# A change to a kernel

A Trainium2 kernel in raw Bass. Each change is traced through the code before it is run; then its result is given, and at the end why.

## The inputs

From the reference program:

~~~python
kernel_name = 'mk_gps_d2_gnn_r8_571f91'
~~~

The reference program's inputs, by name, type and shape:

~~~text
x: float32 [6250, 256]
src: int32 [206250]
dst: int32 [206250]
L0_gnn_Wq: float32 [256, 256]
L0_gnn_bq: float32 [256]
L0_gnn_Wk: float32 [256, 256]
L0_gnn_bk: float32 [256]
L0_gnn_Wv: float32 [256, 256]
L0_gnn_bv: float32 [256]
L0_gnn_Wo: float32 [256, 256]
L0_gnn_bo: float32 [256]
L0_mix_W_qkv: float32 [256, 768]
L0_mix_b_qkv: float32 [768]
L0_mix_W_out: float32 [256, 256]
L0_mix_b_out: float32 [256]
L0_ffn_W1: float32 [256, 1024]
L0_ffn_b1: float32 [1024]
L0_ffn_Wg: float32 [1024, 8]
L0_ffn_bg: float32 [8]
L0_ffn_Wd: float32 [8, 1024, 256]
L0_ffn_bd: float32 [8, 256]
L1_gnn_W_left: float32 [512, 256]
L1_gnn_b_left: float32 [256]
L1_gnn_W_right: float32 [256, 256]
L1_mix_Wq: float32 [256, 256]
L1_mix_bq: float32 [256]
L1_mix_Wk: float32 [256, 256]
L1_mix_bk: float32 [256]
L1_mix_Wv: float32 [256, 256]
L1_mix_bv: float32 [256]
L1_mix_Wfc: float32 [256, 256]
L1_mix_bfc: float32 [256]
L1_ffn_W_gat: float32 [256, 16]
L1_ffn_att_src: float32 [4, 4]
L1_ffn_att_dst: float32 [4, 4]
L1_ffn_b_gat: float32 [16]
L1_ffn_ln_gamma: float32 [16]
L1_ffn_ln_beta: float32 [16]
L1_ffn_W1: float32 [4, 256, 512]
L1_ffn_b1: float32 [4, 512]
L1_ffn_W2: float32 [4, 512, 256]
L1_ffn_b2: float32 [4, 256]
L1_ffn_edge_index: int32 [2, 131072]
~~~

## The kernel

This version passes the check below. Parts that the changes do not touch are left out, as marked.

~~~python
from contextlib import ExitStack
import numpy as np
import concourse.bass as bass
from concourse import mybir
ALU = mybir.AluOpType
ACT = mybir.ActivationFunctionType
F32 = mybir.dt.float32
BF16 = mybir.dt.bfloat16
I32 = mybir.dt.int32
AX = mybir.AxisListType
P = 128
N = 6250
C = 256
NT = 50
NP = NT * P
# ... lines 16 to 19 left out
def wait_reg(eng, sem, value):
    eng.wait_ge(sem, value)
    if not isinstance(value, int):
        eng.nop(nofuse=True)
def after(eng, sem, t):
    wait_reg(eng, sem, t + 1 + PRIME)
def after_dma(eng, sem, t, per=1):
    wait_reg(eng, sem, (t + 1 + PRIME) * (16 * per))
def loaded(eng, sem, t, s, per=1, slots=2):
    wait_reg(eng, sem, (t - s) * (16 * per // slots) + 16 * per)
class Chain:
    def __init__(self, eng, sem, per):
        self.eng, self.sem, self.per = eng, sem, per
    def start_once(self):
        self.base, self.k = 0, 0
    def start(self, t):
        self.base, self.k = t * self.per, 0
    def __call__(self, ins):
        self.k += 1
        ins.then_inc(self.sem, 1)
        wait_reg(self.eng, self.sem, self.base + self.k)
    def end(self):
        assert self.k == self.per, (self.k, self.per)
def skewed(eng, head, tail, n=NT):
# ... lines 44 to 52 left out
def two_ahead(eng, head, tail, n=NT):
# ... lines 54 to 62 left out
def ring(eng, body, n=NT, slots=2, first=0):
    with eng.Fori(first // slots, n // slots) as j:
        for s in range(slots):
            body(slots * j + s, s)
def semaphores(nc, c, before="", after=""):
    held = []
    def sem(name):
        held.append(nc.alloc_semaphore(before + name + after))
        return held[-1]
# ... lines 72 to 80 left out
def row_of(ap):
    return ap.rearrange("(a n) -> a n", a=1)
def prime(sp, sems, dma_sems=()):
    for s in sems:
        sp.sem_inc(s, PRIME)
    for s, per in dma_sems:
        sp.sem_inc(s, 16 * PRIME * per)
def constants(nc, k, x):
    with ExitStack() as c:
# ... lines 90 to 93 left out
        sem = semaphores(nc, c)
        s_set, s_copied, s_iota, s_mask = (sem(n) for n in ("const_set", "x_copied", "const_iota", "const_mask"))
        block = c.enter_context(nc.Block())
        @block.gpsimd
        def _(pool):
            pool.memset(zeros[:], 0.0).then_inc(s_set, 1)
            pool.memset(k.ident[:], 0.0).then_inc(s_set, 1)
            pool.memset(k.ones[:], 1.0).then_inc(s_set, 1)
# ... lines 102 to 112 left out
            pool.iota(node[:], [[P, NT]], 0, 1).then_inc(s_iota, 1)
            pool.iota(itmp[:], [[1, P]], 0, 0).then_inc(s_iota, 1)
            pool.iota(ipart[:], [[1, 1]], 0, 1).then_inc(s_iota, 1)
            pool.wait_ge(s_set, 10)
        @block.vector
        def _(dve):
            dve.wait_ge(s_iota, 3)
            dve.tensor_scalar(k.valid[:], node[:], float(N), None, ALU.is_lt).then_inc(s_mask, 1)
            dve.tensor_copy(k.nodef[:], node[:]).then_inc(s_mask, 1)
            dve.tensor_copy(k.iota[:], itmp[:]).then_inc(s_mask, 1)
            dve.tensor_copy(k.part[:], ipart[:]).then_inc(s_mask, 1)
            dve.wait_ge(s_mask, 4)
        @block.sync
        def _(sp):
            sp.dma_start(k.XP[0:N, :], x).then_inc(s_copied, 16)
            sp.wait_ge(s_set, 1)
            tail = NP - N
            sp.dma_start(k.XP[N:N + P, :], zeros[:]).then_inc(s_copied, 16)
            sp.dma_start(k.XP[N + P:NP, :], zeros[0:tail - P, :]).then_inc(s_copied, 16)
            sp.wait_ge(s_copied, 48)
def layernorm_dve(dve, link, xt, xn, st, mv, ve, rstd, var_ready, rstd_ready, xn_done, t, wait_xn_free):
    link(dve.bn_stats(st[:], xt))
    link(dve.bn_aggr(mv[:], st[:]))
    dve.tensor_scalar(ve[:], mv[:, 1:2], LN_EPS, None, ALU.add).then_inc(var_ready, 1)
    wait_xn_free()
# ... lines 138 to 143 stand in the diff
        sb = lambda name, shape, dt=F32: c.enter_context(nc.sbuf_tensor(name, shape, dt))
        sem = semaphores(nc, c)
        wcat = sb("wcat", [P, KC, W3])
        bcat = sb("bcat", [P, W3])
        wout = sb("wout", [P, KC, C])
# ... lines 149 to 170 left out
        psT = c.enter_context(nc.psum_tensor("psT", [P, KC, P], F32))
        psP = c.enter_context(nc.psum_tensor("psP", [P, 3, 512], F32))
        psK = c.enter_context(nc.psum_tensor("psK", [P, KC, C], F32))
        psN = c.enter_context(nc.psum_tensor("psN", [P, 512], F32))
        psM = c.enter_context(nc.psum_tensor("psM", [P, KC, C], F32))
# ... lines 176 to 180 left out
                                                         ("mean_done", "sq_done", "q4_done", "k2_done", "k4_done"))
        q2_done, acc_done = sem("q2_done"), sem("acc_done")
        stored_q, stored_kv, stored_m = sem("stored_q"), sem("stored_kv"), sem("stored_m")
        ln_step, mix_step, act_step = sem("ln_step"), sem("mix_step"), sem("act_step")
        kvT_sb, norm_sb, root_done, kvw_ps, fin = (sem(n) for n in
# ... lines 186 to 195 stand in the diff
                sp.dma_start(wcat[:, :, o:o + n], src.rearrange("(a p) n -> p a n", p=P)).then_inc(w_in, 16)
            for src, o, n in [(w["L0_gnn_bq"], 0, C), (w["L0_gnn_bk"], C, C), (w["L0_gnn_bv"], 2 * C, C),
# ... lines 198 to 203 stand in the diff
                sp.dma_start(rows(k.KV, t), allp[:, C:3 * C]).then_inc(stored_kv, 16)
                sp.dma_start(rows(k.MV, t)[:, C:2 * C], allp[:, 5 * C:6 * C]).then_inc(stored_m, 16)
# ... lines 206 to 216 stand in the diff
                after(pool, var_ready, t)
                pool.tensor_tensor(rstd[:], ve[:], k.neghalf[:], ALU.pow).then_inc(rstd_ready, 1)
            def tail(t, s):
                after(pool, sq_done, t)
                pool.tensor_tensor(q4[:], q4s[:], k.half[:], ALU.pow).then_inc(q4_done, 1)
            skewed(pool, head, tail)
            pool.wait_ge(norm_sb, 1)
            pool.tensor_tensor(cr[:], cn[:], k.half[:].to_broadcast([P, KC]), ALU.pow).then_inc(root_done, 1)
        @block.vector
        def _(dve):
            ln = Chain(dve, ln_step, 2)
            mix = Chain(dve, mix_step, 6)
            def head(t, s):
                ln.start(t)
                loaded(dve, x_in[s], t, s)
                layernorm_dve(dve, ln, xt[:, s, :], xn[:], st, mv, ve, rstd, var_ready, rstd_ready, xn_done,
                              t, lambda: after(dve, xT_ps, t - 1))
                ln.end()
            def tail(t, s):
                mix.start(t)
                after_dma(dve, stored_q, t - 1)
                after_dma(dve, stored_kv, t - 1)
                after_dma(dve, stored_m, t - 1, 2)
# ... lines 240 to 248 left out
                dve.tensor_scalar(k2[:], sq[:, 1, :], r2[:, 1:2], k.valid[:, bass.ds(t, 1)], ALU.mult, ALU.mult)\
                    .then_inc(k2_done, 1)
                after(dve, q4_done, t)
                mix(dve.tensor_scalar(qn[:], q4[:], r2[:, 0:1], 1e-12, ALU.mult, ALU.max))
                mix(dve.reciprocal(qr[:], qn[:]))
                mix(dve.tensor_scalar(qn[:], qr[:], r2[:, 0:1], None, ALU.mult))
                dve.tensor_scalar(q2[:], sq[:, 0, :], qn[:, 0:1], None, ALU.mult).then_inc(q2_done, 1)
# ... lines 256 to 263 stand in the diff
            dve.wait_ge(kvw_ps, 1)
            dve.wait_ge(root_done, 1)
            dve.tensor_scalar(cn[:], cr[:], 1e-12, float(np.sqrt(N)), ALU.max, ALU.mult).then_inc(fin, 1)
            dve.wait_ge(fin, 1)
# ... lines 268 to 273 left out
        def _(act):
            step = Chain(act, act_step, 2)
            def head(t, s):
                after(act, xT_ps, t)
                after(act, proj_done, t - 1)
                act.activation(xT[:], psT[:], ACT.Copy).then_inc(xT_sb, 1)
            def tail(t, s):
                step.start(t)
                after(act, mean_done, t)
                after(act, q2_done, t - 1)
                step(act.activation(sq[:, 0, :], allp[:, 3 * C:4 * C], ACT.Square, bias=nmean[:, 0:1], accum_out=s2[:, 0:1]))
# ... lines 285 to 293 left out
        def _(pe):
            pe.wait_ge(w_in, 16 * 9)
            def head(t, s):
# ... lines 297 to 308 left out
            def tail(t, s):
                after(pe, k4_done, t)
                after(pe, k2_done, t)
                for a in range(KC):
                    pe.matmul(psK[:, a, :], allp[:, 5 * C + a * P:5 * C + (a + 1) * P], k2[:],
                              start=False, stop=False, skip_group_check=True)
                for a in range(KC):
                    last = pe.matmul(psN[:, a:a + 1], k4[:, a * P:(a + 1) * P], k.ones[:, 0:1],
                                     start=False, stop=False, skip_group_check=True)
# ... lines 318 to 324 stand in the diff
                    last = pe.matmul(psM[:, a, :], kvT[:, d, a * P:(a + 1) * P], wout[:, d, :],
                                     start=(d == 0), stop=(d == KC - 1))
            last.then_inc(kvw_ps, 1)
class MixOutput:
    def __init__(self, nc, k, w, c, sem):
        self.k, self.w = k, w
        sb = lambda name, shape, dt=F32: c.enter_context(nc.sbuf_tensor("a_" + name, shape, dt))
# ... lines 332 to 335 left out
        self.psT = c.enter_context(nc.psum_tensor("a_psT", [P, 4, P], F32))
        self.psO = c.enter_context(nc.psum_tensor("a_psO", [P, 512], F32))
# ... lines 338 to 340 left out
    def primed(self):
        return [self.ps_T, self.sb_T, self.ps_O, self.xb_done, self.out_done]
# ... lines 343 to 347 left out
    def load(self, sp, t):
        after(sp, self.ps_T, t - 1)
        after_dma(sp, self.stored, t - 1)
        sp.dma_start(self.mvt[:], rows(self.k.MV, t)).then_inc(self.t_in, 16)
        sp.dma_start(self.xt[:], rows(self.k.XP, t)).then_inc(self.t_in, 16)
# ... lines 353 to 355 left out
    def dve_start(self, dve):
        dve.wait_ge(self.w_in, 48)
        dve.tensor_tensor(self.bias[:], self.bias[:], self.bias2[:], ALU.add).then_inc(self.bias_done, 1)
        dve.wait_ge(self.bias_done, 1)
    def dve_step(self, dve, t):
        loaded(dve, self.t_in, t, 0, per=2, slots=1)
        dve.tensor_tensor(self.xt[:], self.xt[:], self.bias[:], ALU.add).then_inc(self.xb_done, 1)
        after(dve, self.xb_done, t)
        after(dve, self.ps_O, t)
        dve.tensor_tensor(self.xt[:], self.xt[:], self.psO[:, 0:C], ALU.add).then_inc(self.out_done, 1)
# ... lines 366 to 369 left out
    def pe_step(self, pe, t):
# ... lines 371 to 374 left out
        last.then_inc(self.ps_T, 1)
        after(pe, self.sb_T, t)
        after(pe, self.out_done, t - 1)
        for a in range(4):
# ... lines 379 to 456 stand in the diff
        sem = semaphores(nc, c, after=tag)
        incl, tot, end, pos = sb("incl", [P, nt]), sb("tot", [P, nt]), sb("end", [P, nt]), sb("pos", [P, nt])
        lane, tmp, tmp2 = sb("lane", [P, nt]), sb("tmp", [P, nt]), sb("tmp2", [P, nt])
        starts = sb("starts", [P, P])
        onesr = sb("onesr", [P, nt])
        cmp = sb("cmp", [P, nt, P])
        psA = c.enter_context(nc.psum_tensor("psA" + tag, [P, 512], F32))
        psB = c.enter_context(nc.psum_tensor("psB" + tag, [P, 512], F32))
        summed, step = sem("summed"), sem("rank_step")
        block = c.enter_context(nc.Block())
        @block.tensor
        def _(pe):
            pe.matmul(psA[:, 0:nt], k.ones[:], cnt, start=True, stop=True)
            pe.matmul(psB[:, 0:nt], k.upper[:], cnt, start=True, stop=True).then_inc(summed, 1)
        @block.vector
        def _(dve):
            link = Chain(dve, step, None)
# ... lines 474 to 494 left out
def edge_attention(nc, k, w):
    scale = float(DK) ** -0.5
    D1, S1 = DK + 1, BLK + 1
    with ExitStack() as c:
        sb = lambda name, shape, dt=F32: c.enter_context(nc.sbuf_tensor(name, shape, dt))
        sem = semaphores(nc, c)
# ... lines 501 to 516 left out
        set_done, dve_step, d_done, pv_done, a_done, s_done = (sem("e_" + n) for n in (
# ... lines 518 to 521 left out
        block = c.enter_context(nc.Block())
        pairs = NBA // 2
        def paired(eng, pair, n=pairs):
# ... lines 525 to 531 left out
        def _(sp):
# ... lines 533 to 535 left out
            def fetch(b, s):
                after(sp, pv_done, b - 2)
                sp.dma_start(idx[:, s, 0, :], src_l[:, bass.ds(b * BLK, BLK)]).then_inc(idx_in[s], 16)
                sp.dma_start(idx[:, s, 1, :], dst_l[:, bass.ds(b * BLK, BLK)]).then_inc(idx_in[s], 16)
            def store(b, s):
                after(sp, o_done, b)
                sp.dma_start(pt[:, bass.ds(b * BLK, BLK), :], O[:]).then_inc(stored, 16)
            def pair(j, tile):
                if tile:
                    mix.load(sp, j)
                for s in range(2):
                    fetch(2 * j + 2 + s, s)
                    store(2 * j + s, s)
                if tile:
                    mix.store(sp, j)
# ... lines 551 to 569 left out
        def _(dve):
            dve.memset(bias[:], -BIG).then_inc(set_done, 1)
            dve.memset(M[:], -BIG).then_inc(set_done, 1)
            dve.memset(CX[:], 0.0).then_inc(set_done, 1)
            dve.memset(A[:], 0.0).then_inc(set_done, 1)
            dve.wait_ge(set_done, 4)
            step = Chain(dve, dve_step, 8)
            mix.dve_start(dve)
            def body(b, s):
# ... lines 579 to 596 left out
                dve.tensor_tensor(PV[:, 0:DK, :, 1:S1], kv[:, s, :, C:2 * C].rearrange("p j (d h) -> p d h j", h=HEADS),
                                  E[:, 0].unsqueeze(1).to_broadcast([P, DK, HEADS, BLK]), ALU.mult).then_inc(pv_done, 1)
# ... lines 599 to 604 left out
            def pair(j, tile):
                body(2 * j, 0)
                body(2 * j + 1, 1)
                if tile:
                    mix.dve_step(dve, j)
            paired(dve, pair)
        @block.scalar
        def _(act):
            act.wait_ge(set_done, 4)
            def body(b, s):
# ... lines 615 to 623 left out
                act.activation(O[:, :, D1 * HEADS:], M[:, :, 1:S1].rearrange("p h j -> p j h"), ACT.Copy).then_inc(o_done, 1)
            def pair(j, tile):
                body(2 * j, 0)
                if tile:
                    mix.act_step(act, j)
                body(2 * j + 1, 1)
            paired(act, pair)
        @block.tensor
        def _(pe):
            pe.wait_ge(mix.w_in, 48)
            with pe.Fori(0, NT) as j:
                mix.pe_step(pe, j)
def join_lanes(nc, k, table, length, last_node, first_node, H, D1, scale, incoming, tag):
    W = (D1 + 1) * H if H else D1
    with ExitStack() as c:
        sb = lambda name, shape, dt=F32: c.enter_context(nc.sbuf_tensor(name + tag, shape, dt))
        sem = semaphores(nc, c, after=tag)
# ... lines 641 to 644 left out
        ps = c.enter_context(nc.psum_tensor("j_ps" + tag, [P, 512], F32))
        psW = c.enter_context(nc.psum_tensor("j_psW" + tag, [P, 512], F32))
        psV = c.enter_context(nc.psum_tensor("j_psV" + tag, [P, 512], F32))
        ends_in, step, exp_done, spread, turned, joined, stored, pool_set = (sem("j_" + n) for n in (
            "ends_in", "step", "exp_done", "spread", "turned", "joined", "stored", "pool_set"))
        diag_done, wt_done, x_done, wm_done, inc_done = (sem("j_" + n) for n in ("diag_done", "wt_done", "x_done", "wm_done", "inc_done"))
        block = c.enter_context(nc.Block())
        heads = max(H, 1)
        @block.sync
        def _(sp):
            sp.dma_start(ends[:], table.rearrange("(p i) f -> p i f", i=length)[:, length - 1, :]).then_inc(ends_in, 16)
            sp.wait_ge(pool_set, 2 if H else 1)
            sp.dma_start(incoming[P:P + 1, :], none[:]).then_inc(stored, 16)
            sp.wait_ge(inc_done, heads)
            sp.dma_start(incoming[0:P, :], inc[:]).then_inc(stored, 16)
            sp.wait_ge(stored, 32)
        @block.gpsimd
        def _(pool):
            pool.memset(none[:], 0.0).then_inc(pool_set, 1)
            if H:
                pool.wait_ge(pool_set, 1)
                pool.memset(none[:, D1 * H:], -BIG).then_inc(pool_set, 1)
# ... lines 667 to 697 left out
        def _(act):
            if H:
                for h in range(H):
                    act.wait_ge(x_done, h + 1)
                    act.activation(X[:], X[:], ACT.Exp, scale=scale).then_inc(exp_done, 1)
        @block.tensor
        def _(pe):
            pe.wait_ge(diag_done, 1)
            pe.matmul(ps[:, 0:P], k.ones[:], diag[:], start=True, stop=True).then_inc(spread, 1)
            for h in range(heads):
                if H:
                    pe.wait_ge(diag_done, h + 2)
                    pe.matmul(ps[:, 0:P], k.ones[:], diag[:], start=True, stop=True).then_inc(spread, 1)
# ... lines 711 to 717 left out
def attention_output(nc, k, w):
# ... lines 719 to 721 left out
    with ExitStack() as c:
        sb = lambda name, shape, dt=F32: c.enter_context(nc.sbuf_tensor(name, shape, dt))
        sem = semaphores(nc, c)
# ... lines 725 to 742 left out
        idx_done, step, d_done, e_done, att_done, ps_T, sb_T, ps_O, out_done, stored = (
            sem("b_" + n) for n in ("idx_done", "step", "d_done", "e_done", "att_done", "ps_T", "sb_T", "ps_O",
                                    "out_done", "stored"))
        block = c.enter_context(nc.Block())
        @block.sync
        def _(sp):
            prime(sp, [idx_done, d_done, e_done, att_done, ps_T, sb_T, ps_O, out_done], [(stored, 1)])
            sp.dma_start(wo[:], w["L0_gnn_Wo"].rearrange("(a p) n -> p a n", p=P)).then_inc(w_in, 16)
            def load(t, s):
                after(sp, out_done, t - 2)
                sp.dma_start(xm[:, s, :], rows(k.X1M, t)).then_inc(x_in[s], 16)
# ... lines 754 to 759 left out
        def _(pool):
            def gather(t, s):
                after(pool, idx_done, t)
                after(pool, att_done, t - 2)
                for g, (tab, width) in enumerate(((k.PT, W), (k.INC, W))):
                    pool.indirect_dma_start(r[:, s, g, :], None, tab,
                                            bass.IndirectOffsetOnAxis(ap=idx[:, s, g:g + 1], axis=0)).then_inc(r_in[s], 16)
            ring(pool, gather)
        @block.vector
        def _(dve):
            ch = Chain(dve, step, 5)
            def index(t, s):
# ... lines 772 to 774 left out
                dve.tensor_copy(idx[:, s, 1:2], k.inc_i[:, bass.ds(t, 1)]).then_inc(idx_done, 1)
            def body(t, s):
# ... lines 777 to 780 left out
                dve.tensor_tensor(D[:], m, Mx[:].unsqueeze(1).to_broadcast([P, 2, HEADS]), ALU.subtract).then_inc(d_done, 1)
# ... lines 782 to 789 left out
                dve.tensor_tensor(att[:].rearrange("p (d h) -> p d h", h=HEADS), U[:, 0:DK],
                                  rz[:].unsqueeze(1).to_broadcast([P, DK, HEADS]), ALU.mult).then_inc(att_done, 1)
# ... lines 792 to 810 left out
        def _(act):
            def body(t, s):
                after(act, d_done, t)
                act.activation(E[:], D[:], ACT.Exp, scale=scale).then_inc(e_done, 1)
                after(act, ps_T, t)
                after(act, ps_O, t - 1)
                act.activation(aT[:], psT[:], ACT.Copy).then_inc(sb_T, 1)
            ring(act, body)
# ... lines 819 to 834 left out
TG = EG // P
HG = 64
LG = EG // P + HG
HE = 4
SB = 8
def gat_count(nc, k, w):
    HB = 16
    with ExitStack() as c:
        sb = lambda name, shape, dt=F32: c.enter_context(nc.sbuf_tensor("c_" + name, shape, dt))
        sem = semaphores(nc, c, before="c_")
        nat_i, nat = sb("nat_i", [P, 2, TG], I32), sb("nat", [P, 2, TG])
        tmp_i = sb("tmp_i", [P, TG], I32)
        oh_lo, oh_hi = sb("oh_lo", [P, 2, HB, P], BF16), sb("oh_hi", [P, 2, HB, HG], BF16)
        psT = [c.enter_context(nc.psum_tensor(f"c_psT{i}", [P, TG], F32)) for i in range(2)]
        psC = c.enter_context(nc.psum_tensor("c_psC", [P, HG], F32))
        nat_in, step, nat_done, turned, ready, onehots, counted = (sem(n) for n in (
            "nat_in", "step", "nat_done", "turned", "ready", "onehots", "counted"))
        block = c.enter_context(nc.Block())
        @block.sync
        def _(sp):
            prime(sp, [onehots, counted])
            for i in range(2):
                sp.dma_start(nat_i[:, i, :].rearrange("i (b p) -> i b p", p=P),
                             w["L1_ffn_edge_index"][i].rearrange("(b i p) -> i b p", i=P, p=P)).then_inc(nat_in, 16)
        @block.tensor
        def _(pe):
# ... lines 861 to 866 left out
            def body(b, s):
                after(pe, onehots, b)
                for j in range(HB):
                    last = pe.matmul(psC[:], oh_lo[:, s, j, :], oh_hi[:, s, j, :], start=False, stop=False,
                                     skip_group_check=True)
                last.then_inc(counted, 1)
            ring(pe, body, n=TG // HB)
        @block.vector
        def _(dve):
# ... lines 876 to 878 left out
            dve.tensor_scalar(nat[:, 0, :], nat_i[:, 0, :], float(N - 1), None, ALU.min).then_inc(nat_done, 1)
# ... lines 880 to 888 left out
            def body(b, s):
                after(dve, counted, b - 2)
                dve.tensor_tensor(oh_lo[:, s], k.iota[:].unsqueeze(1).to_broadcast([P, HB, P]),
                                  k.lo[:, bass.ds(b * HB, HB)].unsqueeze(2).to_broadcast([P, HB, P]), ALU.is_equal)
                dve.tensor_tensor(oh_hi[:, s], k.iota[:, 0:HG].unsqueeze(1).to_broadcast([P, HB, HG]),
                                  k.hi[:, bass.ds(b * HB, HB)].unsqueeze(2).to_broadcast([P, HB, HG]), ALU.is_equal)\
                    .then_inc(onehots, 1)
# ... lines 896 to 898 left out
class GatSort:
    blocks = TG // SB
    def __init__(self, nc, k, w, c, sem, psC, psR):
        self.k, self.w, self.psC, self.psR = k, w, psC, psR
        sb = lambda name, shape, dt=F32: c.enter_context(nc.sbuf_tensor("o_" + name, shape, dt))
# ... lines 904 to 907 left out
        self.oh_lo, self.oh_hi = sb("oh_lo", [P, 2, SB, P], BF16), sb("oh_hi", [P, 2, SB, HG], BF16)
# ... lines 909 to 923 left out
        self.counted, self.c_sb = sem("counted"), sem("c_sb")
        self.rank_step, self.rank_done = sem("rank_step"), sem("rank_done")
        self.sel_step, self.sel_done, self.pos_done = sem("sel_step"), sem("sel_done"), sem("pos_done")
    def primed(self):
        return [self.hots_done, self.rank_done, self.sel_done, self.pos_done, self.dbf_done, self.counted, self.c_sb,
                self.r_done]
# ... lines 930 to 949 left out
    def dve_start(self, dve):
        k = self.k
        link = Chain(dve, self.setup, None)
# ... lines 953 to 994 left out
    def dve_step(self, dve, b, s):
# ... lines 996 to 1031 left out
    def pe_start(self, pe):
        pe.wait_ge(self.base_done, 1)
        pe.matmul(self.psC, self.k.ident[:], self.base[:], start=True, stop=True).then_inc(self.init_done, 1)
    def pe_step(self, pe, b, s):
# ... lines 1036 to 1042 left out
        for j in range(SB):
            last = pe.matmul(self.psC, self.oh_lo[:, s, j, :], self.oh_hi[:, s, j, :], start=False, stop=j == SB - 1,
                             skip_group_check=True)
        last.then_inc(self.counted, 1)
GT = 5
NG = NT // GT
# ... lines 1049 to 1052 left out
def routed_ffn(nc, k, w, second, x_in_dram, x_out_dram):
# ... lines 1054 to 1057 left out
    with ExitStack() as c:
        sb = lambda name, shape, dt=F32: c.enter_context(nc.sbuf_tensor(name + tag, shape, dt))
        sem = semaphores(nc, c, after=tag)
# ... lines 1061 to 1087 left out
        if not second:
            psR = c.enter_context(nc.psum_tensor("psR" + tag, [P, SB, HG], F32))
            sort = GatSort(nc, k, w, c, sem, psH[:, 0, HALF:HALF + HG], psR[:])
        block = c.enter_context(nc.Block())
# ... lines 1092 to 1096 left out
        def _(sp):
# ... lines 1098 to 1117 left out
            def load(g, s):
                after_dma(sp, stored, g - 2, GT)
                sp.dma_start(xg[:, s], group(x_in_dram, g)).then_inc(x_in[s], 16)
# ... lines 1121 to 1132 left out
        BG = 2 + YS if sort else 0
        breaks = (MH // 4, 3 * MH // 4)
        NEXT = 6
        rest = range(NG * BG, GatSort.blocks) if sort else ()
# ... lines 1137 to 1151 left out
            def body(g, s, more):
                for n in range(BG):
                    if n == 2 + NEXT and more:
                        power(g + 1)
                    sort.pool_step(pool, *slot(g, n))
                if not sort and more:
                    power(g + 1)
# ... lines 1159 to 1329 left out
def normed_nodes(nc, k, w):
    CA = C + 1
    with ExitStack() as c:
        sb = lambda name, shape, dt=F32: c.enter_context(nc.sbuf_tensor("n_" + name, shape, dt))
        sem = semaphores(nc, c, before="n_")
# ... lines 1335 to 1340 left out
        set_done, var_ready, rstd_ready, xn_done, xm_done, acc_done, stored, ln_step, fin = (sem(n) for n in (
            "set_done", "var_ready", "rstd_ready", "xn_done", "xm_done", "acc_done", "stored", "ln_step", "fin"))
        block = c.enter_context(nc.Block())
        @block.sync
        def _(sp):
            prime(sp, [var_ready, rstd_ready, xn_done, xm_done, acc_done], [(stored, 1)])
            def load(t, s):
                after(sp, xn_done, t - 2)
                sp.dma_start(xt[:, s, :], rows(k.X2, t)).then_inc(x_in[s], 16)
# ... lines 1350 to 1355 left out
        def _(pool):
            def power(t, s):
                after(pool, var_ready, t)
                pool.tensor_tensor(rstd[:], ve[:], k.neghalf[:], ALU.pow).then_inc(rstd_ready, 1)
            ring(pool, power)
# ... lines 1361 to 1368 left out
            def body(t, s):
                ln.start(t)
                loaded(dve, x_in[s], t, s)
                layernorm_dve(dve, ln, xt[:, s, :], xn[:, 0:C], st, mv, ve, rstd, var_ready, rstd_ready, xn_done, t,
                              lambda: free(t))
                ln.end()
                dve.tensor_scalar(xm[:], xn[:], k.valid[:, bass.ds(t, 1)], None, ALU.mult).then_inc(xm_done, 1)
                after(dve, xm_done, t)
# ... lines 1377 to 1389 left out
            def body(t, s):
                after(pe, xm_done, t)
                for a in range(KC):
                    pe.matmul(psG[a][:, 0:CA], xm[:, a * P:(a + 1) * P], xn[:], start=False, stop=False, skip_group_check=True)
                pe.matmul(psG[2][0:1, 0:CA], xm[:, C:CA], xn[:], start=False, stop=False, skip_group_check=True)\
                    .then_inc(acc_done, 1)
            ring(pe, body)
def fold_second_layer(nc, k, w):
    CA = C + 1
    with ExitStack() as c:
        sb = lambda name, shape, dt=F32: c.enter_context(nc.sbuf_tensor("g_" + name, shape, dt))
        sem = semaphores(nc, c, before="g_")
# ... lines 1402 to 1415 left out
        ps = [c.enter_context(nc.psum_tensor(f"g_ps{a}", [P, KC, C], F32)) for a in range(3)]
        psr = c.enter_context(nc.psum_tensor("g_psr", [P, 512], F32))
        w_in, iota_done, step, turned, turned_sb, mm, mm_sb = (sem(n) for n in (
            "w_in", "iota_done", "step", "turned", "turned_sb", "mm", "mm_sb"))
        block = c.enter_context(nc.Block())
# ... lines 1421 to 1438 left out
        def _(pool):
            pool.iota(gi[:], [[1, C]], 0, 0).then_inc(iota_done, 1)
            pool.iota(pi[:], [[P, KC]], 0, 1).then_inc(iota_done, 1)
# ... lines 1442 to 1477 left out
        def _(pe):
# ... lines 1479 to 1486 left out
            for o in range(3):
                dst, cols = (ps[0][:, o, :], slice(o * P, (o + 1) * P)) if o < KC else (psr[0:1, 0:C], slice(C, CA))
# ... lines 1489 to 1512 left out
def edge_sums(nc, k):
    with ExitStack() as c:
        sb = lambda name, shape, dt=F32: c.enter_context(nc.sbuf_tensor("s_" + name, shape, dt))
        sem = semaphores(nc, c, before="s_")
        idx = sb("idx", [P, SLE, BLK], I32)
        x = sb("x", [P, SLE, BLK, C])
        same = sb("same", [P, BLK])
# ... lines 1520 to 1523 left out
        step, sums_done, set_done, carried = sem("step"), sem("sums_done"), sem("set_done"), sem("carried")
        lanes_in = sem("lanes_in")
        block = c.enter_context(nc.Block())
        ps = k.PS.rearrange("(p i) f -> p i f", i=LA)
        @block.sync
        def _(sp):
            prime(sp, [sums_done, carried])
            sp.dma_start(k.srci[:], k.SRCL).then_inc(lanes_in, 16)
            sp.dma_start(k.same[:], k.SAMEL).then_inc(lanes_in, 16)
            sp.wait_ge(lanes_in, 32)
            def fetch(b, s):
                after(sp, carried, b - SLE)
                sp.dma_start(idx[:, s, :], k.srci[:, bass.ds(b * BLK, BLK)]).then_inc(idx_in[s], 16)
            ring(sp, fetch, n=NBA, slots=SLE)
        @block.scalar
        def _(act):
            def store(b, s):
                after(act, sums_done, b)
                act.dma_start(ps[:, bass.ds(b * BLK, BLK), :], x[:, s]).then_inc(stored[s], 16)
            ring(act, store, n=NBA, slots=SLE)
            for s in range(SLE):
                act.wait_ge(stored[s], 16 * (NBA // SLE))
# ... lines 1546 to 1560 left out
        def _(dve):
            ch = Chain(dve, step, BLK)
            dve.memset(carry[:], 0.0).then_inc(set_done, 1)
            dve.wait_ge(set_done, 1)
# ... lines 1565 to 1582 left out
def second_layer_nodes(nc, k, w):
    with ExitStack() as c:
        sb = lambda name, shape, dt=F32: c.enter_context(nc.sbuf_tensor("m_" + name, shape, dt))
        sem = semaphores(nc, c, before="m_")
# ... lines 1587 to 1603 left out
        (idx_done, hn_done, xb_done, ps_T, sb_T, ps_O, x3_done, var_ready, rstd_ready, xn_done,
         ps_U, sb_U, ps_G, g_done) = tiles = [sem(n) for n in names]
        stored_x, stored_g, ln_step, step = sem("stored_x"), sem("stored_g"), sem("ln_step"), sem("step")
        rc_done = sem("rc_done")
        block = c.enter_context(nc.Block())
        @block.sync
        def _(sp):
            prime(sp, tiles, [(stored_x, 1), (stored_g, 1)])
            def load(t, s):
                after(sp, ps_T, t - 2)
                after(sp, xb_done, t - 2)
                sp.dma_start(xn[:, s, :], rows(k.XN2, t)).then_inc(x_in[s], 16)
                sp.dma_start(x2[:, s, :], rows(k.X2, t)).then_inc(x_in[s], 16)
# ... lines 1617 to 1637 left out
        def _(dve):
            ln = Chain(dve, ln_step, 2)
            ch = Chain(dve, step, 1)
            dve.tensor_scalar(rc[:], k.cnt[:], 1.0, None, ALU.max).then_inc(rc_done, 1)
# ... lines 1642 to 1644 left out
            def index(t, s):
# ... lines 1646 to 1648 left out
                dve.tensor_copy(idx[:, s, 1:2], k.inc_i[:, bass.ds(t, 1)]).then_inc(idx_done, 1)
            def body(t, s):
# ... lines 1651 to 1655 left out
                dve.tensor_scalar(hn[:], rsum[:], rc[:, bass.ds(t, 1)], None, ALU.mult).then_inc(hn_done, 1)
# ... lines 1657 to 1685 left out
            def body(t, s):
                after(act, ps_T, t)
                after(act, ps_O, t - 1)
                act.activation(hT[:], psT[:], ACT.Copy).then_inc(sb_T, 1)
                after(act, ps_U, t)
                after(act, ps_G, t - 1)
                act.activation(yT[:], psU[:], ACT.Copy).then_inc(sb_U, 1)
# ... lines 1693 to 1721 left out
def gat_edges(nc, k):
    GB = 16
    R = 24
    with ExitStack() as c:
        sb = lambda name, shape, dt=F32: c.enter_context(nc.sbuf_tensor("t_" + name, shape, dt))
        sem = semaphores(nc, c, before="t_")
# ... lines 1728 to 1731 left out
        same, bias = sb("same", [P, LG]), sb("bias", [P, LG])
# ... lines 1733 to 1736 left out
        sd_in, gn_in, zeroed, zero_st, placed, z_in, first_done, g0_in, moved, idx_done, step, e_done, x_done, p_done, stored = (
# ... lines 1738 to 1740 left out
        block = c.enter_context(nc.Block())
# ... lines 1742 to 1774 left out
        def _(dve):
# ... lines 1776 to 1786 left out
            def index(b, s):
                dve.tensor_copy(idx[:, s, :], sd[:, bass.ds(b * GB, GB), 0]).then_inc(idx_done, 1)
            def move(b, s):
                loaded(dve, g_in[s], b, s, per=GB)
                dve.tensor_copy(g[:, bass.ds(b * GB, GB), :], gr[:, s]).then_inc(moved, 1)
# ... lines 1792 to 1829 left out
        def _(act):
            act.wait_ge(e_done, 1)
            act.activation(pz, pz, ACT.Exp).then_inc(x_done, 1)
            act.activation(e[:], e[:], ACT.Exp).then_inc(x_done, 1)
def gat_gates(nc, k, w):
    R = 24
    with ExitStack() as c:
        sb = lambda name, shape, dt=F32: c.enter_context(nc.sbuf_tensor("h_" + name, shape, dt))
        sem = semaphores(nc, c, before="h_")
# ... lines 1839 to 1849 left out
        v_in, r_in, step, d_done, d_exp, var_done, rstd_done, x_done, x_exp = (sem(n) for n in (
            "v_in", "r_in", "step", "d_done", "d_exp", "var_done", "rstd_done", "x_done", "x_exp"))
        block = c.enter_context(nc.Block())
        @block.sync
        def _(sp):
            for i, n in enumerate(("L1_ffn_b_gat", "L1_ffn_ln_gamma", "L1_ffn_ln_beta")):
                sp.dma_start(vec[:, i, :], w[n].partition_broadcast(P)).then_inc(v_in, 16)
        @block.gpsimd
        def _(pool):
            for t in range(NT):
                for i, (tab, ix) in enumerate(((k.PG, k.pos2_i), (k.ING, k.inc2_i))):
                    pool.indirect_dma_start(r[:, i, t, :], None, tab,
                                            bass.IndirectOffsetOnAxis(ap=ix[:, t:t + 1], axis=0)).then_inc(r_in, 16)
            pool.wait_ge(var_done, 1)
            pool.tensor_tensor(rstd[:], var[:], k.neghalf[:].to_broadcast([P, NT]), ALU.pow).then_inc(rstd_done, 1)
        @block.scalar
        def _(act):
            act.wait_ge(d_done, 1)
            act.activation(D[:], D[:], ACT.Exp).then_inc(d_exp, 1)
            act.wait_ge(x_done, 1)
            act.activation(ex[:], ex[:], ACT.Exp).then_inc(x_exp, 1)
# ... lines 1871 to 1928 left out
def program(nc, w, out, scratch):
    k = Core()
    with ExitStack() as c:
        sb = lambda name, shape, dt=F32: c.enter_context(nc.sbuf_tensor(name, shape, dt))
        k.ident, k.ones = sb("ident", [P, P]), sb("ones", [P, P])
# ... lines 1934 to 1936 left out
        k.iota, k.part = sb("iota", [P, P]), sb("part", [P, 1])
        k.zero1 = k.low[0:1, :]
# ... lines 1939 to 1942 left out
        WA = (DK + 2) * HEADS
        k.PT, k.INC = scratch("PT", [P * LA, WA]), scratch("INC", [P + 1, WA])
        k.SRCL, k.SAMEL = scratch("SRCL", [P, LA], I32), scratch("SAMEL", [P, LA])
        k.first, k.last = sb("first", [P, 1]), sb("last", [P, 1])
        k.cnt, k.start = sb("cnt", [P, NT]), sb("start", [P, NT])
        k.pos_i, k.inc_i = sb("pos_i", [P, NT], I32), sb("inc_i", [P, NT], I32)
        k.X2, k.XN2, k.X3 = scratch("X2", [NP, C]), scratch("XN2", [NP, C]), scratch("X3", [NP, C])
        k.PS, k.INS = scratch("PS", [P * LA, C]), scratch("INS", [P + 1, C])
# ... lines 1951 to 1955 left out
        k.start2_i, k.pos2_i, k.inc2_i = (sb(n, [P, HG], I32) for n in ("start2_i", "pos2_i", "inc2_i"))
        k.first2, k.last2 = sb("first2", [P, 1]), sb("last2", [P, 1])
        k.gate = sb("kgate", [P, NT, HE])
        k.SD, k.ZD = scratch("SD", [P * LG, 2], I32), scratch("ZD", [P * LG, HE])
        k.PG, k.ING = scratch("PG", [P * LG, 24]), scratch("ING", [P + 1, 24])
        constants(nc, k, w["x"])
        with ExitStack() as ca:
# ... lines 1963 to 1969 stand in the diff
            attention_output(nc, k, w)
        with ExitStack() as cg:
            k.pair = cg.enter_context(nc.sbuf_tensor("pair", [P, TG, 2], I32))
            k.lo, k.hi, k.dcol = (cg.enter_context(nc.sbuf_tensor(n, [P, TG], F32)) for n in ("glo", "ghi", "dcol"))
# ... lines 1974 to 1976 left out
        with ExitStack() as ca:
            lane = lambda name, dt: ca.enter_context(nc.sbuf_tensor(name, [P, LA], dt))
            k.srci, k.same = lane("srci2", I32), lane("same2", F32)
# ... lines 1980 to 1982 left out
            join_lanes(nc, k, k.PS, LA, k.last[:, 0:1], k.first[:, 0:1], 0, C, 1.0, k.INS, "_s")
# ... lines 1984 to 1988 left out
_OUTS = [((N, C), "float32")]
# ... lines 1990 to 2001 left out
    def scratch(name, shape, dt=_mybir.dt.float32):
        return nc.dram_tensor(name, shape, dt, kind="Internal").ap()
# ... lines 2004 to 2006 left out
~~~

## The check

Each version is built for the chip and then run in the instruction-level simulator with its race detector on. The run must end, and the outputs must be finite and agree with the reference within bounds. A version can fail by a data race, a semaphore race, a deadlock, NaN or inf, wrong values, a read of memory that it has not written, or a refusal by the build. The simulator fills memory that was never written with NaN and refuses most reads of bytes that still belong to an earlier tile.

## Change 1, to the kernel above

~~~diff
--- before.py
+++ after.py
@@ -138,6 +138,78 @@
     after(dve, rstd_ready, t)
     dve.tensor_scalar(xn, xt, mv[:, 0:1], rstd[:, 0:1], ALU.subtract, ALU.mult).then_inc(xn_done, 1)
     after(dve, xn_done, t)
+EA = 206250
+BLK = 13
+LA = 1612
+NBA = LA // BLK
+HEADS = 8
+DK = C // HEADS
+class LaneLists:
+    full = EA // LA
+    rest = EA - full * LA
+    def __init__(self, nc, k, w, c, sem):
+        self.k, self.w = k, w
+        sb = lambda name, shape, dt=F32: c.enter_context(nc.sbuf_tensor("l_" + name, shape, dt))
+        self.lo_i, self.lo = sb("lo_i", [P, LA], I32), sb("lo", [P, LA])
+        self.hi_i, self.hi = sb("hi_i", [P, LA], I32), sb("hi", [P, LA])
+        self.dstf = sb("dstf", [P, LA])
+        self.oh_lo = sb("oh_lo", [P, 2, BLK, P], BF16)
+        self.oh_hi = sb("oh_hi", [P, 2, BLK, NT], BF16)
+        self.psC = c.enter_context(nc.psum_tensor("l_psC", [P, NT], F32))
+        self.set_done, self.in_done, self.dve_done = sem("l_set_done"), sem("l_in_done"), sem("l_dve_step")
+        self.onehots, self.counted = sem("l_onehots"), sem("l_counted")
+        self.same_done, self.kept = sem("l_same_done"), sem("l_kept")
+    def primed(self):
+        return [self.onehots, self.counted]
+    def load(self, sp):
+        k, full, rest = self.k, self.full, self.rest
+        sp.wait_ge(self.set_done, 2)
+        for tile, src in ((k.srci, self.w["src"]), (k.dsti, self.w["dst"])):
+            sp.dma_start(tile[0:full, :], src[0:full * LA].rearrange("(p i) -> p i", i=LA)).then_inc(self.in_done, 16)
+            sp.dma_start(tile[full:P, 0:rest], row_of(src[full * LA:EA])).then_inc(self.in_done, 16)
+    def keep(self, sp):
+        sp.wait_ge(self.in_done, 64)
+        sp.wait_ge(self.same_done, 1)
+        sp.dma_start(self.k.SRCL, self.k.srci[:]).then_inc(self.kept, 16)
+        sp.dma_start(self.k.SAMEL, self.k.same[:]).then_inc(self.kept, 16)
+        sp.wait_ge(self.kept, 32)
+    def pad(self, pool):
+        pool.memset(self.k.srci[:], 0).then_inc(self.set_done, 1)
+        pool.memset(self.k.dsti[:], N).then_inc(self.set_done, 1)
+    def dve_start(self, dve):
+        k, dstf = self.k, self.dstf
+        link = self.link = Chain(dve, self.dve_done, None)
+        link.start_once()
+        dve.wait_ge(self.in_done, 64)
+        link(dve.tensor_scalar(self.lo_i[:], k.dsti[:], P - 1, None, ALU.bitwise_and))
+        link(dve.tensor_scalar(self.hi_i[:], k.dsti[:], 7, None, ALU.logical_shift_right))
+        link(dve.tensor_copy(self.lo[:], self.lo_i[:]))
+        link(dve.tensor_copy(self.hi[:], self.hi_i[:]))
+        link(dve.tensor_copy(dstf[:], k.dsti[:]))
+        link(dve.memset(k.same[:, 0:1], 0.0))
+        dve.tensor_tensor(k.same[:, 1:LA], dstf[:, 1:LA], dstf[:, 0:LA - 1], ALU.is_equal).then_inc(self.same_done, 1)
+        link(dve.tensor_copy(k.first[:], dstf[:, 0:1]))
+        link(dve.tensor_copy(k.last[:], dstf[:, LA - 1:LA]))
+    def dve_step(self, dve, b, s):
+        k = self.k
+        after(dve, self.counted, b - 2)
+        dve.tensor_tensor(self.oh_lo[:, s], k.iota[:].unsqueeze(1).to_broadcast([P, BLK, P]),
+                          self.lo[:, bass.ds(b * BLK, BLK)].unsqueeze(2).to_broadcast([P, BLK, P]), ALU.is_equal)
+        dve.tensor_tensor(self.oh_hi[:, s], k.iota[:, 0:NT].unsqueeze(1).to_broadcast([P, BLK, NT]),
+                          self.hi[:, bass.ds(b * BLK, BLK)].unsqueeze(2).to_broadcast([P, BLK, NT]), ALU.is_equal)\
+            .then_inc(self.onehots, 1)
+    def dve_end(self, dve):
+        after(dve, self.counted, NBA - 1)
+        self.link(dve.tensor_copy(self.k.cnt[:], self.psC[:]))
+    def pe_start(self, pe):
+        pe.wait_ge(self.in_done, 64)
+        pe.matmul(self.psC[:], self.k.zero1[:], self.k.ones[0:1, 0:NT], start=True, stop=True)
+    def pe_step(self, pe, b, s):
+        after(pe, self.onehots, b)
+        for j in range(BLK):
+            last = pe.matmul(self.psC[:], self.oh_lo[:, s, j, :], self.oh_hi[:, s, j, :],
+                             start=False, stop=False, skip_group_check=True)
+        last.then_inc(self.counted, 1)
 def project_nodes(nc, k, w):
     W3 = 6 * C
     with ExitStack() as c:
@@ -186,10 +258,34 @@
                                                        ("kvT_sb", "norm_sb", "root_done", "kvw_ps", "fin"))
         tiles = [var_ready, rstd_ready, xn_done, xT_ps, xT_sb, proj_done, evac_done, mean_done, sq_done,
                  q4_done, k2_done, k4_done, q2_done, acc_done]
+        lists = LaneLists(nc, k, w, c, sem)
         block = c.enter_context(nc.Block())
+        LB = 6
+        with_blocks = NBA // LB
+        assert with_blocks < NT // 2 and (NBA - with_blocks * LB) % 2 == 0
+        def beside(eng, head, tail, step):
+            def pair(j, blocks):
+                head(2 * j + 1, 1)
+                for i in range(LB // 2 if blocks else 0):
+                    step(eng, j * LB + i, i % 2)
+                tail(2 * j, 0)
+                head(2 * j + 2, 0)
+                for i in range(LB // 2, LB if blocks else 0):
+                    step(eng, j * LB + i, i % 2)
+                tail(2 * j + 1, 1)
+            head(0, 0)
+            with eng.Fori(0, with_blocks) as j:
+                pair(j, True)
+            with eng.Fori(with_blocks, NT // 2 - 1) as j:
+                pair(j, False)
+            for b in range(with_blocks * LB, NBA):
+                step(eng, b, b % 2)
+            head(NT - 1, 1)
+            tail(NT - 2, 0)
+            tail(NT - 1, 1)
         @block.sync
         def _(sp):
-            prime(sp, tiles, [(stored_q, 1), (stored_kv, 1), (stored_m, 2)])
+            prime(sp, tiles + lists.primed(), [(stored_q, 1), (stored_kv, 1), (stored_m, 2)])
             cols = [(w["L0_gnn_Wq"], 0, C), (w["L0_gnn_Wk"], C, C), (w["L0_gnn_Wv"], 2 * C, C),
                     (w["L0_mix_W_qkv"], 3 * C, 3 * C)]
             for src, o, n in cols:
@@ -198,6 +294,7 @@
                               (w["L0_mix_b_qkv"], 3 * C, 3 * C)]:
                 sp.dma_start(bcat[:, o:o + n], src.partition_broadcast(P)).then_inc(w_in, 16)
             sp.dma_start(wout[:], w["L0_mix_W_out"].rearrange("(a p) n -> p a n", p=P)).then_inc(w_in, 16)
+            lists.load(sp)
             def store(t, s):
                 after(sp, evac_done, t)
                 sp.dma_start(rows(k.Q, t), allp[:, 0:C]).then_inc(stored_q, 16)
@@ -206,11 +303,13 @@
                 after(sp, q2_done, t)
                 sp.dma_start(rows(k.MV, t)[:, 0:C], q2[:]).then_inc(stored_m, 16)
             ring(sp, store)
+            lists.keep(sp)
             after_dma(sp, stored_q, NT - 1)
             after_dma(sp, stored_kv, NT - 1)
             after_dma(sp, stored_m, NT - 1, 2)
         @block.gpsimd
         def _(pool):
+            lists.pad(pool)
             def head(t, s):
                 after(pool, xn_done, t - 2)
                 pool.dma_start(xt[:, s, :], rows(k.XP, t)).then_inc(x_in[s], 16)
@@ -256,8 +355,10 @@
                 after(dve, k2_done, t)
                 after(dve, q2_done, t)
                 mix.end()
+            lists.dve_start(dve)
             dve.wait_ge(w_in, 16 * 9)
-            skewed(dve, head, tail)
+            beside(dve, head, tail, lists.dve_step)
+            lists.dve_end(dve)
             after(dve, acc_done, NT - 1)
             dve.tensor_copy(kvT[:], psK[:]).then_inc(kvT_sb, 1)
             dve.tensor_copy(cn[:], psN[:, 0:KC]).then_inc(norm_sb, 1)
@@ -318,7 +419,8 @@
                 last.then_inc(acc_done, 1)
             pe.matmul(psK[:].rearrange("p a n -> p (a n)"), k.zero1[:], bcat[0:1, 0:512], start=True, stop=True)
             pe.matmul(psN[:, 0:KC], k.zero1[:], bcat[0:1, 0:KC], start=True, stop=True)
-            skewed(pe, head, tail)
+            lists.pe_start(pe)
+            beside(pe, head, tail, lists.pe_step)
             pe.wait_ge(kvT_sb, 1)
             for a in range(KC):
                 for d in range(KC):
@@ -379,78 +481,6 @@
             rhs = self.k.M1[:, a, :] if a < KC else self.wout[:, a - KC, :]
             last = pe.matmul(self.psO[:, 0:C], self.mT[:, a, :], rhs, start=(a == 0), stop=(a == 3))
         last.then_inc(self.ps_O, 1)
-EA = 206250
-BLK = 13
-LA = 1612
-NBA = LA // BLK
-HEADS = 8
-DK = C // HEADS
-def lane_lists(nc, k, w):
-    with ExitStack() as c:
-        sb = lambda name, shape, dt=F32: c.enter_context(nc.sbuf_tensor(name, shape, dt))
-        sem = semaphores(nc, c)
-        lo_i, lo = sb("lo_i", [P, LA], I32), sb("lo", [P, LA])
-        hi_i, hi = sb("hi_i", [P, LA], I32), sb("hi", [P, LA])
-        dstf = sb("dstf", [P, LA])
-        oh_lo = sb("oh_lo", [P, 2, BLK, P], BF16)
-        oh_hi = sb("oh_hi", [P, 2, BLK, NT], BF16)
-        psC = c.enter_context(nc.psum_tensor("psC", [P, NT], F32))
-        set_done, in_done, dve_step, onehots, counted, same_done, kept = (sem(n) for n in (
-            "l_set_done", "l_in_done", "l_dve_step", "l_onehots", "l_counted", "l_same_done", "l_kept"))
-        block = c.enter_context(nc.Block())
-        full = EA // LA
-        rest = EA - full * LA
-        @block.sync
-        def _(sp):
-            prime(sp, [onehots, counted])
-            sp.wait_ge(set_done, 2)
-            for tile, src in ((k.srci, w["src"]), (k.dsti, w["dst"])):
-                sp.dma_start(tile[0:full, :], src[0:full * LA].rearrange("(p i) -> p i", i=LA)).then_inc(in_done, 16)
-                sp.dma_start(tile[full:P, 0:rest], row_of(src[full * LA:EA])).then_inc(in_done, 16)
-            sp.wait_ge(in_done, 64)
-            sp.wait_ge(same_done, 1)
-            sp.dma_start(k.SRCL, k.srci[:]).then_inc(kept, 16)
-            sp.dma_start(k.SAMEL, k.same[:]).then_inc(kept, 16)
-            sp.wait_ge(kept, 32)
-        @block.gpsimd
-        def _(pool):
-            pool.memset(k.srci[:], 0).then_inc(set_done, 1)
-            pool.memset(k.dsti[:], N).then_inc(set_done, 1)
-        @block.vector
-        def _(dve):
-            link = Chain(dve, dve_step, None)
-            link.start_once()
-            dve.wait_ge(in_done, 64)
-            link(dve.tensor_scalar(lo_i[:], k.dsti[:], P - 1, None, ALU.bitwise_and))
-            link(dve.tensor_scalar(hi_i[:], k.dsti[:], 7, None, ALU.logical_shift_right))
-            link(dve.tensor_copy(lo[:], lo_i[:]))
-            link(dve.tensor_copy(hi[:], hi_i[:]))
-            link(dve.tensor_copy(dstf[:], k.dsti[:]))
-            link(dve.memset(k.same[:, 0:1], 0.0))
-            dve.tensor_tensor(k.same[:, 1:LA], dstf[:, 1:LA], dstf[:, 0:LA - 1], ALU.is_equal).then_inc(same_done, 1)
-            link(dve.tensor_copy(k.first[:], dstf[:, 0:1]))
-            link(dve.tensor_copy(k.last[:], dstf[:, LA - 1:LA]))
-            def body(b, s):
-                after(dve, counted, b - 2)
-                dve.tensor_tensor(oh_lo[:, s], k.iota[:].unsqueeze(1).to_broadcast([P, BLK, P]),
-                                  lo[:, bass.ds(b * BLK, BLK)].unsqueeze(2).to_broadcast([P, BLK, P]), ALU.is_equal)
-                dve.tensor_tensor(oh_hi[:, s], k.iota[:, 0:NT].unsqueeze(1).to_broadcast([P, BLK, NT]),
-                                  hi[:, bass.ds(b * BLK, BLK)].unsqueeze(2).to_broadcast([P, BLK, NT]), ALU.is_equal)\
-                    .then_inc(onehots, 1)
-            ring(dve, body, n=NBA)
-            after(dve, counted, NBA - 1)
-            link(dve.tensor_copy(k.cnt[:], psC[:]))
-        @block.tensor
-        def _(pe):
-            pe.wait_ge(in_done, 64)
-            pe.matmul(psC[:], k.zero1[:], k.ones[0:1, 0:NT], start=True, stop=True)
-            def body(b, s):
-                after(pe, onehots, b)
-                for j in range(BLK):
-                    last = pe.matmul(psC[:], oh_lo[:, s, j, :], oh_hi[:, s, j, :],
-                                     start=False, stop=False, skip_group_check=True)
-                last.then_inc(counted, 1)
-            ring(pe, body, n=NBA)
 def rank_nodes(nc, k, cnt, nt, length, start, pos_i, inc_i, tag):
     with ExitStack() as c:
         sb = lambda name, shape, dt=F32: c.enter_context(nc.sbuf_tensor(name + tag, shape, dt))
@@ -1963,7 +1993,6 @@
             lane = lambda name, dt: ca.enter_context(nc.sbuf_tensor(name, [P, LA], dt))
             k.srci, k.dsti, k.same = lane("srci", I32), lane("dsti", I32), lane("same", F32)
             project_nodes(nc, k, w)
-            lane_lists(nc, k, w)
             rank_nodes(nc, k, k.cnt[:], NT, LA, k.start[:], k.pos_i[:], k.inc_i[:], "_a")
             edge_attention(nc, k, w)
             join_lanes(nc, k, k.PT, LA, k.last[:, 0:1], k.first[:, 0:1], HEADS, DK + 1, float(DK) ** -0.5, k.INC, "_a")
~~~

### Trace

1. The hunks, in order.
 - Hunk 1 adds class `LaneLists`: five `[P, LA]` tiles, two-slot `oh_lo` and `oh_hi`, PSUM `l_psC` `[P, NT]`, and seven semaphores named `l_...`.
 - Hunk 2 builds `lists` inside `project_nodes` and defines `beside`, with `LB = 6`.
 - Hunk 2 also extends `prime` with `onehots` and `counted`.
 - Hunk 3 adds `lists.load(sp)` before the store ring.
 - Hunk 4 adds `lists.keep(sp)` after the ring and `lists.pad(pool)` before the pool loop.
 - Hunk 5 puts `dve_start` first, replaces DVE's `skewed` with `beside(..., lists.dve_step)`, and adds `dve_end`.
 - Hunk 6 does the same on PE with `pe_start` and `pe_step`.
 - Hunks 7 and 8 remove `lane_lists` and its call.

2. Space. The moved tiles take 5 * 1612 * 4 = 32240 bytes, 2 * 13 * 128 * 2 = 6656 and 2 * 13 * 50 * 2 = 2600, which is 41496 bytes per partition. The rest of the SBUF total stands partly in left-out lines and cannot be formed. In PSUM, `psT` needs one bank, `psP` three, and `psK`, `psN`, `psM` one each: seven banks. `l_psC` needs 200 bytes in an eighth. The Trainium skill's PSUM page gives eight 2 KiB banks, so the printed tensors fit. Whether lines 176 to 180 hold another is not printed.

3. Who writes the moved data before its first read? `pad` fills `k.srci` and `k.dsti`, raising `set_done` to 2. `load` waits `set_done` 2, then issues four DMAs of 16 each onto `in_done`. `dve_start` and `pe_start` wait `in_done` 64, the full sum of four, so no partial completion can meet it. `k.iota`, `k.ones` and `zero1` come from constants ahead of this phase. `same_done` and `in_done` guard `keep`. The data path closes at `dve.wait_ge(self.in_done, 64)`.

4. Start-up order. SP issues weights, then waits `set_done`, which pool gives with no wait of its own. DVE `dve_start` needs only `in_done`. PE waits `w_in` 144, then `in_done`. Pool's head loads x with `xn_done` primed. Nothing here is circular.

5. Coverage of `beside`. `NBA` = 1612 / 13 = 124, and `with_blocks` = 20. The asserts hold, since 20 < 25 and 124 - 120 = 4 is even. Pair j runs heads 2j+1 and 2j+2 and tails 2j and 2j+1. Over j = 0..23, heads 1..48 and tails 0..47 run, then head 49 and tails 48 and 49. Steps 0..119 run in the loop and 120..123 after it. Slot parity is i % 2, and 6j is even, so b and s agree. Indices are complete.

6. Now the interleaving of the two engines for j = 0, written out.
 - DVE: head(0), head(1), step 0, step 1, step 2, tail(0), head(2), step 3, step 4, step 5, tail(1).
 - PE: head(0), head(1), step 0, step 1, step 2, tail(0), and so on.
 Each DVE step begins `after(dve, self.counted, b - 2)`, which waits for b - 1 + `PRIME`. With `prime` having added `PRIME`, steps 0 and 1 pass at once. Step 2 waits for `PRIME` + 1, so it needs PE step 0 to have run `last.then_inc(self.counted, 1)`.

7. Can PE reach step 0? It must first finish head(1). What does PE's head do? Lines 297 to 308 are left out, but the printed lines around them narrow this. PE's printed tail has only the `psK` and `psN` matmuls, so the transposes into `psT` and the projection into `psP` lie in the head. ACT's head confirms the chain: it waits `xT_ps` t and `proj_done` t - 1, copies into `xT`, and raises `xT_sb`.

8. Who empties `psP`? It is `[P, 3, 512]`, which is 1536 columns = `W3`: exactly one tile of projections and no second slot. The projection of tile 1 therefore overwrites that of tile 0 and needs `evac_done` 0. Which engine raises `evac_done`?
 - Pool cannot touch PSUM, by the PSUM page.
 - ACT's head is printed in full and does no evacuation. ACT's tail waits `mean_done` and then already reads `allp`.
 - DVE's head is printed in full and only normalises.
 - DVE's tail opens by waiting `stored_q`, `stored_kv` and `stored_m` for t - 1, the readers of `allp`. That is what a writer of `allp` must wait for.
 So tile t is evacuated in DVE tail(t), in left-out lines 240 to 248.

9. Does this close into a cycle? On j = 0:
 - PE head(1) stands before its projection until `evac_done` 0.
 - `evac_done` 0 comes from DVE tail(0), which follows DVE step 2 in program order.
 - DVE step 2 stands on `counted` at `PRIME` + 1.
 - That increment comes from PE step 0, behind PE head(1) in program order.
 Both streams execute their waits in order, so neither passes. No other engine raises `counted` or `evac_done`: SP primes each once, before the loop. If `PRIME` were larger, wait and prime would shift together, so its left-out value does not matter.

10. Would the old order have escaped? The removed block ran after `project_nodes`, where PE had no projection between steps, and a two-slot ring was enough. With `skewed`, DVE goes head(1) and then tail(0), with nothing between that needs PE beyond head(0): DVE head(1) waits `xT_ps` 0 only. The new group of three steps against two slots of `oh_lo` puts a wait on PE's later work in front of the evacuation. A group of two would have found both slots free.

11. Does the second half behave likewise? DVE steps 3, 4 and 5 stand between head(2) and tail(1). Step 5 needs `counted` of block 3, behind PE head(2), which needs `evac_done` 1 from DVE tail(1). The same shape appears, though the first half is met first.

12. Remaining places. In `pe_step`, `start=False` follows the `start=True` zero matmul over all 50 columns and 128 partitions, so the `has_written` bits are set before accumulation. `dve_end` waits `counted` for block 123 before reading `l_psC`. The slot reuse of `oh_lo` is held by `counted` b - 2, and the write of `oh_lo` precedes `oh_hi` on the in-order DVE queue, with the increment on the second; the Vector page's warning about stale same-engine reads does not involve a PE reader. None of this is reached past block 1.

13. Weighing. The sole strong finding is the cycle between PE head(1) and DVE step 2. It depends on no timing, but on the unseen PE head holding its `psP` reuse wait, which the single-slot `psP` demands. Were that wait absent, the overwrite of `psP` would be a race instead. The forecast is that the run stops in the first pair, with DVE waiting on `counted` and PE waiting on `evac_done`.

Verdict before the run: it deadlocks (chance of passing: 7 in 100).

### Result

The version deadlocked.

~~~text
DeadlockException: Deadlock detected!
simulate(): machine quiescent with 5 timeline(s) still parked — deadlock:
  Core 0: DVE waits for PE, PE waits for DVE.
  The program has branches, so an instruction said to be still to come may never run.
  Core 0: DVE is stuck at I-388 (EventSemaphore, just before kernel.py:196): l_counted (Sem132) is 4 and must be >= 5. PE I-1066 (Matmult, kernel.py:210) would add 1, but comes 21 instructions after I-1041, where PE is stuck; 9 more instructions would add to it.
  Core 0: PE is stuck at I-1041 (EventSemaphore, just before kernel.py:407): evac_done (Sem109) is 4 and must be >= 5. DVE I-417 (TensorTensor, kernel.py:341) would add 1, but comes 12 instructions after I-388, where DVE is stuck; 5 more instructions would add to it.
  Core 0: ACT is stuck at I-917 (EventSemaphore, just before kernel.py:385): mean_done (Sem110) is 4 and must be >= 5. DVE I-427 (TensorScalarPtr, kernel.py:344) would add 1, but comes 17 instructions after I-388, where DVE is stuck; 5 more instructions would add to it.
  Core 0: PL is stuck at I-250 (EventSemaphore, just before kernel.py:320): sq_done (Sem111) is 4 and must be >= 5. ACT I-934 (Activation, kernel.py:387) would add 1, but comes 9 instructions after I-917, where ACT is stuck; 3 more instructions would add to it.
  Core 0: SP is stuck at I-157 (EventSemaphore, just before kernel.py:300): evac_done (Sem109) is 4 and must be >= 5. DVE I-417 (TensorTensor, kernel.py:341) would add 1, but comes 12 instructions after I-388, where DVE is stuck; 5 more instructions would add to it.
~~~

## Trying a fix

Step 9 of the trace names this cycle: I-388 is DVE's third counting step, wanting `l_counted` 5; I-1041 is PE's head(1), wanting `evac_done` 5. A repair must put PE's counting steps ahead of the head that needs DVE's next tail; step 11's second half needs it too.

~~~diff
--- before.py
+++ after.py
@@ -266,11 +266,11 @@
         def beside(eng, head, tail, step):
             def pair(j, blocks):
-                head(2 * j + 1, 1)
                 for i in range(LB // 2 if blocks else 0):
                     step(eng, j * LB + i, i % 2)
+                head(2 * j + 1, 1)
                 tail(2 * j, 0)
-                head(2 * j + 2, 0)
                 for i in range(LB // 2, LB if blocks else 0):
                     step(eng, j * LB + i, i % 2)
+                head(2 * j + 2, 0)
                 tail(2 * j + 1, 1)
             head(0, 0)
~~~

While DVE counts, PE can finish its earlier head and tail: the evacuation and the other DVE products they need come from DVE heads and tails already issued. Heads and tails keep their relative order, and counts, slots and space stay as they were. The risk is a hidden dependency in the left-out ACT or PE lines, or a race the deadlock masked; both look small, since the trailing four steps already use this order. Chance of passing: 88 in 100.

The patched version passed the check.

The run confirms that the patched order ends and gives correct results in both halves of `pair`; it was not run on a chip. The patch cures the cycle but adds more order than needed. `beside` is shared, so DVE's `head(2 * j + 1, 1)` and `head(2 * j + 2, 0)` now also follow three counting steps, though moving PE's steps alone would break this cycle. The try's "must" was too strong: leaving PE as it was and moving DVE's counting steps behind its next tail would break this cycle as well (not run). Given up is issuing DVE's next layer norm ahead of those steps.

## Why change 1 failed

The deciding rule comes from the code: each engine meets its waits in program order, and nothing else raises either semaphore in time. A group of three steps over two one-hot slots needs its partner inside the group.

Before the change, counting ran in a block of its own after `project_nodes`, so no projection stood between its steps. The Trainium skill's page "Debugging Trainium Hangs" lists unsatisfiable semaphore waits as a cause, so a chip would hang too (not run).

The trace in hindsight. The trace's forecast was right, and the cause was the reported one. Steps 6 to 9 decided it, and they hold.

Recounted: 124 blocks, 120 in the loop and 4 after it; heads 1 to 48 and tails 0 to 47 in the pairs; 41496 bytes moved.

Steps 7 to 9 inferred from left-out lines that PE's head waits for the evacuation and that DVE raises it in its tail; the message settles both. Step 10's order inside `skewed` also rested on left-out lines and stays unconfirmed. The race that step 13 mentioned as an alternative did not apply. The build and the patched version's pass remove the bank doubt of step 2.

To carry over. When a producer and consumer loop over a fixed number of slots is woven between the stages of a software pipeline on two engines, write out both program orders. Check whether any of the producer's slot-reuse waits needs a consumer step that stands behind a stage waiting on the producer's own later stage.
